# A change to a kernel

A Trainium2 kernel in raw Bass. Each change is traced through the code before it is run; then its result is given, and at the end why.

## The kernel

This version passes the check below. Parts that the changes do not touch are left out, as marked.

~~~python
import concourse.bass as bass
from concourse import mybir
from contextlib import ExitStack
F32 = mybir.dt.float32
R32 = mybir.dt.float32r
U32 = mybir.dt.uint32
I32 = mybir.dt.int32
ALU = mybir.AluOpType
ACT = mybir.ActivationFunctionType
AX = mybir.AxisListType
P = 128
B, T, D = 8, 256, 128
NT = B * T // P
NBLK = 4
TPB = NT // NBLK
BC = TPB * P
E = 8
HC = 4
EPS = 1e-5
TS = P
NTILE = (2 * NT * P + E * (TS - 1)) // TS
NA = -(-NTILE // 2) * 2
SLOTS_BASE = 2 * NT * P
WSLOTS, XSLOTS, PIECES, LAG = 4, 6, 4, 3
PACK = 8
WORDS = -(-NTILE // PACK)
BEHIND = 3
GLU_COLS = 3 * 512 + 2 * HC + 1
MLP_COLS = 2 * 512 + HC + 1
HD, KVH = 64, 4
QW, SINK, WK = 29, 4, 60
QB = -(-T // QW)
KEYS = SINK + WK
ROWS = 4 * QW
LEFT = WK - QW
XAW = LEFT + QB * QW
QPAD = QB * QW
PADS = 8
HIDDEN = -(2.0 ** 126)
ATTN_COLS = 1024 + 256 + 256 + 1024
QCOL, KCOL, VCOL, OCOL = 0, 1024, 1280, 1536
MASKED = -3.0e38
TINY = 1.1754943508222875e-38
KW, VW, RW, CKW, CRW, CVW, RWKV_COLS = 0, 128, 256, 384, 896, 1024, 1536
C_W, C_U, C_RK, C_RV, C_RR, C_CRK, C_CRR, C_G1, C_B1, C_G2, C_B2, N_COLS = range(12)
NEG_INF = -1e38
class Moe:
    def __init__(self, name, gated):
        self.name, self.gated = name, gated
        self.ups = 2 if gated else 1
        self.cols = GLU_COLS if gated else MLP_COLS
        self.bias_lin = self.ups * 512
        self.bias_act = self.bias_lin + HC * (self.ups - 1)
        self.bias_out = self.bias_act + HC
        self.down = self.bias_out + 1
        self.combine_scale = 0.5 if gated else 1.0
        self.func = ACT.Silu if gated else ACT.Gelu
def turns_of(slots, i):
    return len(range(i, NTILE, slots))
def signals_of_one_use(kind, what):
    if kind in ("glu", "mlp"):
        per = {"_up": HC * NTILE, "_act": HC * NTILE, "_hid": HC * NTILE, "_dn": HC * NTILE, "_gT": NTILE, "_xt": NTILE,
               "_yo": NTILE, "_xn_out": 16 * NBLK, "_logits": 1, "_scattered": 16 * NTILE, "_incl": 1, "_offs": 1,
               "_te": 1, "_weights_in": 16 * 3, "_tile_w": NTILE, "_tile_act": NTILE, "_diag": 1, "_rows": 1, "_out_bias": 2, "_onehot": PIECES, "_table": 1, "_idx": 1, "_gap": 1, "_tanh": 1}
        for i in range(XSLOTS):
            per[f"_xg_in{i}"] = 16 * turns_of(XSLOTS, i)
        for b in range(NBLK):
# ... lines 68 to 70 left out
OF_ONE_KIND = ("_act", "_tile_act", "_shared", "_shared_act", "_out_var", "_out_rstd")
class Stage:
    def __init__(self, kind, use, moe_use):
        self.kind, self.use, self.moe_use = kind, use, moe_use
    def shared(self, what):
        return self.kind in ("glu", "mlp") and what not in OF_ONE_KIND
    def __add__(self, what):
        return ("moe" if self.shared(what) else self.kind) + what
    def at(self, what, value):
        return value + (self.moe_use if self.shared(what) else self.use) * signals_of_one_use(self.kind, what)
def later(value):
    return not isinstance(value, int) or value > 0
def build_program(nc, x_in, glu_pack, glu_gate, glu_gate_b, mlp_pack, mlp_gate, mlp_shared, mlp_rows,
                  attn_pack, rwkv_pack, rwkv_cols, out, stages=("glu", "attn", "glu", "mlp", "rwkv", "mlp")):
    ctx = ExitStack()
    with ctx:
        def sb(name, shape, dt=F32):
            return ctx.enter_context(nc.sbuf_tensor(name, shape, dt))
        sems = {}
        def sem(name):
            if name not in sems:
                sems[name] = ctx.enter_context(nc.semaphore(name))
            return sems[name]
# ... lines 94 to 104 left out
        one_minus = sb("one_minus", [P, 5])
        half_u = sb("half_u", [P, 1])
        xn_tok = sb("xn_tok", [P, 2, TPB, D])
        xn_dram = nc.dram_tensor("xn_rows", [NT * P, D], F32)
        v_rows = nc.dram_tensor("v_rows", [2 * NBLK * 2 * XAW, 256], F32)
        y_dram = nc.dram_tensor("y_rows", [2 * NT * P, D], F32)
        banks = [ctx.enter_context(nc.psum_tensor(f"bank{i}", [P, 512], F32)) for i in range(8)]
        TRS = banks[6:8]
        TR = TRS[0]
        YD = [banks[4][:, 0:D], banks[5][:, 0:D]]
        XT = banks[6][:, 0:TS]
        BIAS = banks[2:4]
        OFFS, TOTS, TABLE = banks[4][:, 0:E], banks[4][:, E:2 * E], banks[4][:, 64:64 + NA]
        tri = sb("tri", [P, P])
        ones_sq = sb("ones_sq", [P, P])
        w8 = sb("w8", [P, E])
        not_first = sb("not_first", [P, E, NT])
        iota128 = sb("iota128", [P, P])
        tile_rows = sb("tile_rows", [P, NA])
        tile_at = sb("tile_at", [P, NTILE])
        code = sb("code", [P, 2 * NT])
        gate_raw = {"glu": sb("glu_gate_raw", [P, E]), "mlp": sb("mlp_gate_raw", [P, E])}
        gate_bias = sb("gate_bias", [P, E])
        shared_raw = sb("shared_raw", [P, D + 1])
        shared_row = sb("shared_row", [1, TPB * D])
# ... lines 130 to 141 left out
        upto = sb("upto", [P, E])
        te_cmp = sb("te_cmp", [1, NTILE, E])
        te_f = sb("te_f", [1, WORDS * PACK])
        te_word = sb("te_word", [1, WORDS], F32)
# ... lines 146 to 158 left out
        wo_raw = sb("wo_raw", [P, ATTN_COLS - OCOL])
        ah = sb("attn_hi", [P, OCOL], R32)
        al = sb("attn_lo", [P, OCOL], R32)
        row_at = sb("row_at", [P, 2])
        key_at = sb("key_at", [P, KEYS])
        seen = sb("seen", [P, 3, KEYS])
        def shared_place(*tensors):
            with ExitStack() as place:
                return [place.enter_context(nc.sbuf_tensor(n, s, d)) for n, s, d in tensors]
        eq_a, oh_a, oh_b, xm_tok, xT_sb, all_w, xg, xt, act_ring, hid, yo, y_in, sh_tok, mix_w, cv_w = shared_place(
            ("eq_a", [P, 2 * NT, NA], F32), ("oh_a", [P, 2 * NT, NA], R32), ("oh_b", [P, 2 * NT, P], R32),
            ("xm_tok", [P, NT, D], F32), ("xT_sb", [P, NBLK, BC], F32), ("all_w", [P, E * GLU_COLS], F32),
            ("xg", [P, XSLOTS, D], F32), ("xt", [P, 2, TS], F32), ("act_ring", [P, 4, TS], F32),
            ("hid", [P, 4, TS], F32), ("yo", [P, NTILE, D], F32),
            ("y_in", [P, 2, NT, D], F32), ("sh_tok", [P, NT, D], F32),
            ("mix_w", [P, 2, 1024], F32), ("cv_w", [P, 512], F32))
        xa_h, xa_l, kd, vd, q_sb, k_sb, v_sb, y_sb, scores, probs, probsT, rowmax, rowsum, rowinv, wo_T = shared_place(
            ("xa_hi", [P, BC], R32), ("xa_lo", [P, BC], R32),
            ("kd", [P, 2, 2, XAW], F32), ("vd", [P, 2, TPB, 2, 2, HD], F32),
            ("q_sb", [P, 2, 2 * QB, 2, 4, QW], F32), ("k_sb", [P, 2, 2 * QB, 2, 2, KEYS], F32),
            ("v_sb", [P, 2, 2, QB, 2, P], F32), ("y_sb", [P, 2, 8, QPAD], F32),
            ("scores", [P, 2, 8, KEYS], F32), ("probs", [P, 4, 8, KEYS], F32), ("probsT", [P, 2, 4 * ROWS], F32),
            ("rowmax", [P, 2, 8], F32), ("rowsum", [P, 2, 8], F32), ("rowinv", [P, 4, 8], F32), ("wo_T", [P, BC], F32))
        wt, = shared_place(("weights", [P, WSLOTS, 1024 + 2 * HC], F32))
        out_bias = y_in[:, 1, NT // 2:NT, :].rearrange("p t d -> p (t d)")
        diag = yo[:, NTILE - E:NTILE, :]
        zero_rows = y_in[:, 1, 0:2, :].rearrange("p t d -> p (t d)")
        attn_raw = y_in[:, 0, :, :].rearrange("p t d -> p (t d)")[:, 0:OCOL]
        rwkv_in = y_in[:, 0, :, :].rearrange("p t d -> p (t d)")[:, 0:RWKV_COLS]
        def overlapped(x):
            first = x[:, :, 0:WK]
            return bass.AP(first.tensor, first.offset, [list(first.ap[0]), list(first.ap[1]), [QW, QB], [1, WK]])
        (xa, xb_f, xin, kf, vf, rf, mm, t1, t2, ss, aa, qf, zf, relu, kc, sig, outs) = shared_place(
            ("xa", [P, 2, 2, T + 1], F32), ("xb", [P, 2, 2, T + 1], F32), ("xin", [P, NT, D], F32),
# ... lines 193 to 198 left out
        def prepared(n):
            return n > 0 and order[n][1] == "rwkv" and order[n - 1][1] == "mlp"
        def feeds(n):
            return n + 1 < len(order) and prepared(n + 1)
        def x_done(n):
            return sem("x_loaded") if n < 0 else sem(order[n][0] + "_x_done")
        def x_at(n, blocks):
            return 16 * NBLK if n < 0 else order[n][0].at("_x_done", blocks)
        chain = [0]
        def link(ins):
            chain[0] += 1
            ins.then_inc(sem("dve_chain"), 1)
            nc.vector.wait_ge(sem("dve_chain"), chain[0])
        block = ctx.enter_context(nc.Block())
        def rstd_pool(pool, st, name, n, slot=0):
            pool.wait_ge(sem(st + name + "_var"), st.at(name + "_var", n + 1))
            pool.tensor_tensor(rstd[:, slot, :], var_eps[:, slot, :], neghalf[:, :], ALU.pow).then_inc(
                sem(st + name + "_rstd"), 1)
        def three(pe, dst, w_h, w_l, v_h, v_l, start=True, stop=True):
            nc.tensor.matmul(dst, w_h, v_h, start=start, stop=False)
            nc.tensor.matmul(dst, w_h, v_l, start=False, stop=False)
            return nc.tensor.matmul(dst, w_l, v_h, start=False, stop=stop)
        def moments(v, st, name, src, slot=0):
            for t in range(TPB):
                ins = nc.vector.bn_stats(stats[:, slot, t, :], src(t))
            link(ins)
            for t in range(TPB):
                ins = nc.vector.bn_aggr(meanvar[:, slot, t, :], stats[:, slot, t, :])
            link(ins)
            nc.vector.tensor_scalar_add(var_eps[:, slot, :], meanvar[:, slot, :, 1], EPS).then_inc(
                sem(st + name + "_var"), 1)
        def normalise(v, st, name, src, n, slot=0, dst=None):
            v.wait_ge(sem(st + name + "_rstd"), st.at(name + "_rstd", n + 1))
            dst = dst or (lambda t: xn_tok[:, slot, t, :])
            for t in range(TPB):
                ins = nc.vector.tensor_scalar(dst(t), src(t), meanvar[:, slot, t, 0:1], rstd[:, slot, t:t + 1],
                                              ALU.subtract, ALU.mult)
            return ins
        def layernorm(v, st, name, src, n, dst=None):
            moments(v, st, name, src)
            return normalise(v, st, name, src, n, 0, dst)
        def all_weights(sp, n, st, m):
            pack = (glu_pack if m.gated else mlp_pack).rearrange("p (e c) -> p e c", e=E)
            here = all_w[:, 0:E * m.cols].rearrange("p (e c) -> p e c", e=E)
            up = m.ups * 512
            for first, there, count in ((up, up + 512, m.down - up), (0, 0, up), (m.down, up, 512)):
                sp.dma_start(here[:, :, first:first + count], pack[:, :, there:there + count]).then_inc(
                    sem(st + "_weights_in"), 16)
        def tile_words(eng, st, which=range(WORDS)):
            eng.wait_ge(sem(st + "_te"), st.at("_te", 1))
            return [eng.value_load(te_i[0:1, i:i + 1], min_val=0, max_val=E ** PACK - 1) for i in which]
        def expert(words, j):
            return (words[j // PACK] >> (3 * (j % PACK))) & (E - 1)
        def zero_values(sp):
            sp.wait_ge(sem("zero_rows_set"), 1)
            runs = 2 * NBLK * 2
            for first, count in ((0, LEFT), (LEFT + T, XAW - LEFT - T)):
                sp.dma_start(bass.AP(v_rows, first * 256, [[XAW * 256, runs], [256, count], [1, 256]]),
                             zero_rows[0:runs, :].unsqueeze(1).broadcast_to([runs, count, 256])).then_inc(
                    sem("v_zero"), 16)
        def moe_sp(sp, n, st, m):
# ... lines 260 to 266 left out
            if n == 0:
                zero_values(sp)
            sp.wait_ge(sem(st + "_scattered"), st.at("_scattered", 16 * NTILE))
            if n == 0:
                sp.wait_ge(sem("attn_w_ready"), 2 * OCOL // 512)
# ... lines 272 to 279 left out
        def gather(pool, n, st, m, j):
            slot = j % XSLOTS
            if j >= XSLOTS:
                pool.wait_ge(sem(st + "_gT"), st.at("_gT", j - XSLOTS + 1))
            pool.indirect_dma_start(
                out=xg[:, slot, :], out_offset=None, in_=xn_dram.ap()[:, :],
                in_offset=bass.IndirectOffsetOnAxis(ap=gidx[:, j:j + 1], axis=0)).then_inc(
                sem(st + f"_xg_in{slot}"), 16)
        def scatter(pool, n, st, m, j):
            pool.wait_ge(sem(st + "_yo"), st.at("_yo", j + 1))
            pool.indirect_dma_start(
                out=y_dram.ap()[:, :], out_offset=bass.IndirectOffsetOnAxis(ap=sidx[:, j:j + 1], axis=0),
                in_=yo[:, j, :], in_offset=None, bounds_check=SLOTS_BASE - 1, oob_is_err=False).then_inc(
                sem(st + "_scattered"), 16)
        def attn_weights(pool):
            pool.wait_ge(sem("attn_in"), 16)
            for c in range(OCOL // 512):
                cols = slice(c * 512, (c + 1) * 512)
                pool.tensor_tensor(ah[:, cols], attn_raw[:, cols], one[:, :].broadcast_to([P, 512]),
                                   ALU.mult).then_inc(sem("attn_w_ready"), 1)
                pool.wait_ge(sem("attn_w_ready"), 2 * c + 1)
                pool.tensor_tensor(al[:, cols], attn_raw[:, cols], ah[:, cols].bitcast(F32),
                                   ALU.subtract).then_inc(sem("attn_w_ready"), 1)
        def moe_pool(pool, n, st, m):
# ... lines 304 to 308 left out
            pool.wait_ge(sem(st + "_idx"), st.at("_idx", 1))
            for j in range(XSLOTS):
                gather(pool, n, st, m, j)
            for j in range(NTILE):
                if j + XSLOTS < NTILE:
                    gather(pool, n, st, m, j + XSLOTS)
                if j >= BEHIND:
                    scatter(pool, n, st, m, j - BEHIND)
            for j in range(NTILE - BEHIND, NTILE):
                scatter(pool, n, st, m, j)
            if not m.gated:
                for b in range(NBLK):
                    rstd_pool(pool, st, "_out", b, b % 2)
        def moe_act(act, n, st, m):
            def enter(b):
                act.wait_ge(sem(st + "_xT"), st.at("_xT", b + 1))
                act.activation(xT_sb[:, b, :], TRS[b % 2][:, :], ACT.Copy).then_inc(sem(st + "_xT_sb"), 1)
# ... lines 326 to 328 left out
            act.activation(tanh_gap[:, :], gap[:, :], ACT.Tanh, scale=0.5).then_inc(sem(st + "_tanh"), 1)
            if not m.gated:
                for b in range(NBLK):
                    act.wait_ge(sem(st + "_shared"), st.at("_shared", b + 1))
                    act.activation(sh_tok[:, TPB * b:TPB * (b + 1), :],
                                   banks[b][:, :].rearrange("p (t d) -> p t d", d=D), ACT.Gelu).then_inc(
                        sem(st + "_shared_act"), 1)
            def tile_in(j):
                act.wait_ge(sem(st + "_gT"), st.at("_gT", j + 1))
                if j >= 2:
                    act.wait_ge(sem(st + "_up"), st.at("_up", HC * (j - 1)))
                act.activation(xt[:, j % 2, :], XT, ACT.Copy).then_inc(sem(st + "_xt"), 1)
            def chunk(j, c):
                k = HC * j + c
                act.wait_ge(sem(st + "_up"), st.at("_up", k + 1))
                dst = act_ring if m.gated else hid
                if k >= 4:
                    if m.gated:
                        act.wait_ge(sem(st + "_hid"), st.at("_hid", k - 3))
                    else:
                        act.wait_ge(sem(st + "_dn"), st.at("_dn", k - 3))
                act.activation(dst[:, k % 4, :], banks[k % 4][:, 0:TS], m.func,
                               bias=wt[:, j % WSLOTS, m.bias_act + c:m.bias_act + c + 1]).then_inc(
                    sem(st + ("_act" if m.gated else "_hid")), 1)
            act.wait_ge(sem(st + "_rows"), st.at("_rows", 1))
            for i in range(2):
                act.activation(out_bias[:, 512 * i:512 * i + 512], BIAS[i][:, :], ACT.Copy).then_inc(
                    sem(st + "_out_bias"), 1)
            def tile_weights(j):
                if j >= WSLOTS:
                    act.wait_ge(sem(st + "_hid"), st.at("_hid", HC * (j - WSLOTS + 1)))
                act.activation(wt[:, j % WSLOTS, 0:512], all_w[:, bass.ds(expert(words, j) * m.cols, 512)],
                               ACT.Copy).then_inc(sem(st + "_tile_act"), 1)
            if m.gated:
                words = tile_words(act, st)
                act.wait_ge(sem(st + "_table"), st.at("_table", 1))
                act.wait_ge(sem(st + "_weights_in"), st.at("_weights_in", 16 * 3))
                for j in range(WSLOTS - 1):
                    tile_weights(j)
            tile_in(0)
            for j in range(NTILE):
                chunk(j, 0)
                chunk(j, 1)
                if j + 1 < NTILE:
                    tile_in(j + 1)
                chunk(j, 2)
                if m.gated and j + WSLOTS - 1 < NTILE:
                    tile_weights(j + WSLOTS - 1)
                chunk(j, 3)
        def moe_pe(pe, n, st, m):
            g = "glu" if m.gated else "mlp"
            def enter(b):
                pe.wait_ge(sem(st + "_in_norm"), st.at("_in_norm", b + 1))
                if b >= 2:
                    pe.wait_ge(sem(st + "_xT_sb"), st.at("_xT_sb", b - 1))
                for t in range(TPB):
                    ins = nc.tensor.transpose(TRS[b % 2][:, t * P:(t + 1) * P], xm_tok[:, TPB * b + t, :], ident[:, :])
                ins.then_inc(sem(st + "_xT"), 1)
            def gates(b):
                pe.wait_ge(sem(st + "_xT_sb"), st.at("_xT_sb", b + 1))
                for t in range(TPB):
                    at = (TPB * b + t) * E
                    ins = nc.tensor.matmul(banks[5][:, at:at + E], xT_sb[:, b, t * P:(t + 1) * P], gate_raw[g][:, :],
                                           start=True, stop=True)
                return ins
# ... lines 394 to 401 left out
            ins.then_inc(sem(st + "_logits"), 1)
            if not m.gated:
                for b in range(NBLK):
                    nc.tensor.matmul(banks[b][:, :], ones_sq[0:1, :], shared_row[0:1, :], start=True, stop=False)
                    for t in range(TPB):
                        ins = nc.tensor.matmul(banks[b][:, t * P:(t + 1) * P], xT_sb[:, b, t * P:(t + 1) * P],
                                               shared_raw[:, 0:D], start=False, stop=t == TPB - 1)
                    ins.then_inc(sem(st + "_shared"), 1)
            pe.wait_ge(sem(st + "_incl"), st.at("_incl", 1))
            nc.tensor.matmul(OFFS, tri[:, :], incl[:, :, NT - 1], start=True, stop=True)
            nc.tensor.matmul(TOTS, ones_sq[:, :], incl[:, :, NT - 1], start=True, stop=True).then_inc(
                sem(st + "_offs"), 1)
            words, first = tile_words(pe, st), [0, 0]
            for i in range(PIECES):
                pe.wait_ge(sem(st + "_onehot"), st.at("_onehot", i + 1))
                for q in range(2 * NT // PIECES):
                    u = 2 * NT // PIECES * i + q
                    ins = nc.tensor.matmul(TABLE, oh_b[:, u, :], oh_a[:, u, :], start=u == 0, stop=u == 2 * NT - 1)
            ins.then_inc(sem(st + "_table"), 1)
            pe.wait_ge(sem(st + "_diag"), st.at("_diag", 1))
            if not m.gated:
                pe.wait_ge(sem(st + "_shared_act"), st.at("_shared_act", NBLK))
            for i in range(2):
                ins = nc.tensor.matmul(BIAS[i][:, :], ones_sq[:, :],
                                       diag[:, 4 * i:4 * i + 4, :].rearrange("p e d -> p (e d)"), start=True, stop=True)
            ins.then_inc(sem(st + "_rows"), 1)
            def tile_in(j):
                slot = j % XSLOTS
                pe.wait_ge(sem(st + f"_xg_in{slot}"), st.at(f"_xg_in{slot}", 16 * (j // XSLOTS + 1)))
                if j:
                    pe.wait_ge(sem(st + "_xt"), st.at("_xt", j))
                nc.tensor.transpose(XT, xg[:, slot, :], ident[:, :]).then_inc(sem(st + "_gT"), 1)
            def up(j, c):
                k, slot = HC * j + c, j % WSLOTS
                if c == 0:
                    pe.wait_ge(sem(st + "_xt"), st.at("_xt", j + 1))
                    pe.wait_ge(sem(st + "_tile_w"), st.at("_tile_w", j + 1))
                    if m.gated:
                        pe.wait_ge(sem(st + "_tile_act"), st.at("_tile_act", j + 1))
                if k >= 4:
                    pe.wait_ge(sem(st + "_hid"), st.at("_hid", k - 3))
                elif not m.gated:
                    pe.wait_ge(sem(st + "_shared_act"), st.at("_shared_act", k + 1))
                if m.gated:
                    nc.tensor.matmul(banks[k % 4][:, TS:2 * TS], wt[:, slot, c * P:(c + 1) * P], xt[:, j % 2, :],
                                     start=True, stop=True)
                o = (m.ups - 1) * 512 + c * P
                nc.tensor.matmul(banks[k % 4][:, 0:TS], wt[:, slot, o:o + P], xt[:, j % 2, :],
                                 start=True, stop=True).then_inc(sem(st + "_up"), 1)
            def down(k):
                j, c = k // HC, k % HC
                pe.wait_ge(sem(st + "_hid"), st.at("_hid", k + 1))
                if c == 0 and j >= 2:
                    pe.wait_ge(sem(st + "_yo"), st.at("_yo", j - 1))
                if c == 0:
                    first[j % 2] = pe.snap(expert(words, j) * m.cols + m.down)
                nc.tensor.matmul(YD[j % 2], hid[:, k % 4, :], all_w[:, bass.ds(first[j % 2] + c * P, P)],
                                 start=c == 0, stop=c == HC - 1).then_inc(sem(st + "_dn"), 1)
            tile_in(0)
            for j in range(NTILE):
                for c in range(HC):
                    up(j, c)
                    k = HC * j + c - LAG
                    if k >= 0:
                        down(k)
                    if c == 1 and j + 1 < NTILE:
                        tile_in(j + 1)
            for k in range(HC * NTILE - LAG, HC * NTILE):
                down(k)
        def moe_dve(v, n, st, m):
            def tokens(b):
                return lambda t: x_tok[:, TPB * b + t, :]
            def enter_moments(b):
                v.wait_ge(x_done(n - 1), x_at(n - 1, b + 1))
                moments(v, st, "_in", tokens(b), b % 2)
            def enter_norm(b):
                normalise(v, st, "_in", tokens(b), b, b % 2, lambda t: xm_tok[:, TPB * b + t, :]).then_inc(
                    sem(st + "_in_norm"), 1)
# ... lines 480 to 485 left out
            def by_token(x):
                return x.unsqueeze(1).broadcast_to(wide)
            weights8 = w8[:, :].unsqueeze(2).broadcast_to(wide)
            v.wait_ge(sem(st + "_logits"), st.at("_logits", 1))
            lg = banks[5][:, 0:NT * E].rearrange("p (t e) -> p e t", e=E)
            if m.gated:
                link(nc.vector.tensor_tensor(logits[:, :, :], lg, gate_bias[:, :].unsqueeze(2).broadcast_to(wide),
                                             ALU.add))
# ... lines 494 to 536 left out
            link(nc.vector.tensor_scalar(pos_a[:, :], pos_i[:, :], -P, None, ALU.bitwise_and))
            per = 2 * NT // PIECES
            for i in range(PIECES):
                us = slice(i * per, (i + 1) * per)
                hi, lo = [P, per, NA], [P, per, P]
# ... lines 542 to 549 left out
            spread = [P, E, D]
            biases = all_w[:, 0:E * m.cols].rearrange("p (e c) -> p e c", e=E)[:, :, m.bias_out:m.bias_out + 1]
            nc.vector.tensor_tensor(diag, ident[:, :].unsqueeze(1).broadcast_to(spread), biases.broadcast_to(spread),
                                    ALU.mult).then_inc(sem(st + "_diag"), 1)
# ... lines 554 to 559 left out
            link(nc.vector.tensor_scalar(w_tok[:, 1, :], tanh_gap[:, :], -s, s, ALU.mult, ALU.add))
            if not m.gated:
                for b in range(NBLK):
                    tb = slice(TPB * b, TPB * (b + 1))
                    v.wait_ge(sem(st + "_shared_act"), st.at("_shared_act", b + 1))
                    nc.vector.tensor_scalar_mul(sh_tok[:, tb, :], sh_tok[:, tb, :], 0.5)
                    link(nc.vector.tensor_tensor(x_tok[:, tb, :], x_tok[:, tb, :],
                                                 half_beta[:, :].unsqueeze(1).broadcast_to([P, TPB, D]), ALU.add))
            def chunk(j, c):
                if not m.gated:
                    return
                k = HC * j + c
                v.wait_ge(sem(st + "_act"), st.at("_act", k + 1))
                if k >= 4:
                    v.wait_ge(sem(st + "_dn"), st.at("_dn", k - 3))
                nc.vector.scalar_tensor_tensor(
                    hid[:, k % 4, :], banks[k % 4][:, TS:2 * TS],
                    wt[:, j % WSLOTS, m.bias_lin + c:m.bias_lin + c + 1],
                    act_ring[:, k % 4, :], ALU.add, ALU.mult).then_inc(sem(st + "_hid"), 1)
            def tile_weights(j):
                slot = j % WSLOTS
                if j >= WSLOTS:
                    v.wait_ge(sem(st + "_hid"), st.at("_hid", HC * (j - WSLOTS + 1)))
                first = v.snap(expert(words, j) * m.cols)
                lo, hi = 512 * (m.ups - 1), m.bias_out
                nc.vector.tensor_copy(wt[:, slot, lo:hi], all_w[:, bass.ds(first + lo, hi - lo)]).then_inc(
                    sem(st + "_tile_w"), 1)
            def tile_out(j):
                v.wait_ge(sem(st + "_dn"), st.at("_dn", HC * (j + 1)))
                nc.vector.tensor_tensor(yo[:, j, :], YD[j % 2], out_bias[:, bass.ds(expert(words, j) * D, D)],
                                        ALU.add).then_inc(sem(st + "_yo"), 1)
            for j in range(WSLOTS - 1):
                tile_weights(j)
            words += tile_words(v, st, range(1, WORDS))
            v.wait_ge(sem(st + "_out_bias"), st.at("_out_bias", 2))
            for j in range(NTILE):
                for c in range(HC):
                    chunk(j, c)
                    if c == HC - 1 and j:
                        tile_out(j - 1)
                    if c == 0 and j + WSLOTS - 1 < NTILE:
                        tile_weights(j + WSLOTS - 1)
                if feeds(n) and 8 <= j < 8 + 11:
                    rwkv_weight(j - 8)
            tile_out(NTILE - 1)
            def mixed(b):
                v.wait_ge(sem(st + f"_y_in0{b}"), st.at(f"_y_in0{b}", 16))
                v.wait_ge(sem(st + f"_y_in1{b}"), st.at(f"_y_in1{b}", 16))
                for k in range(2):
                    for t in range(TPB * b, TPB * (b + 1)):
                        onto = x_tok if m.gated else sh_tok
                        ins = nc.vector.scalar_tensor_tensor(onto[:, t, :], y_in[:, k, t, :], w_tok[:, k, t:t + 1],
                                                             onto[:, t, :], ALU.mult, ALU.add)
                    if k == 0:
                        link(ins)
                return ins
            if m.gated:
                for b in range(NBLK):
                    mixed(b).then_inc(x_done(n), 1)
                return
            def out_moments(b):
                link(mixed(b))
                moments(v, st, "_out", lambda t: sh_tok[:, TPB * b + t, :], b % 2)
            def out_norm(b):
                tb = slice(TPB * b, TPB * (b + 1))
                spread = [P, TPB, D]
                link(normalise(v, st, "_out", lambda t: sh_tok[:, TPB * b + t, :], b, b % 2,
                               lambda t: sh_tok[:, TPB * b + t, :]))
                link(nc.vector.tensor_tensor(sh_tok[:, tb, :], sh_tok[:, tb, :],
                                             half_gamma[:, :].unsqueeze(1).broadcast_to(spread), ALU.mult))
                nc.vector.tensor_tensor(x_tok[:, tb, :], x_tok[:, tb, :], sh_tok[:, tb, :], ALU.add).then_inc(
                    x_done(n), 1)
# ... lines 632 to 636 left out
        def attn_items(i):
            return ((), (), ("V0", "V1"), ("K0", "K1"), ("Q0", "Q1"), ("Q2", "Q3"), ("Q4", "Q5"), ("Q6",), ("Q7",))
        ITEMS = [x for slot in attn_items(0) for x in slot]
        NI = len(ITEMS)
        def evacuated(number, by_dve):
            whole, rest = divmod(number, NI)
            mine = [x[0] == "K" if by_dve else x[0] != "K" for x in ITEMS]
            return whole * sum(mine) + sum(mine[:rest])
        PAIRS = NBLK * QB
        VG = 3
        def v_windows(i, s, h, first, count, width, step):
            at = ((h * NBLK + i) * 2 + s) * XAW + first
            return bass.AP(v_rows, at * 256, [[256, width], [step * 256, count], [1, 256]])
# ... lines 650 to 683 left out
            def normal(u):
                pool.wait_ge(sem(st + "_rowinv"), st.at("_rowinv", u + 1))
                pr = probs[0:ROWS, u % 4, :, :]
                pool.tensor_tensor(pr, pr, rowinv[0:ROWS, u % 4, :].unsqueeze(2).broadcast_to([ROWS, 8, KEYS]),
                                   ALU.mult).then_inc(sem(st + "_probs"), 1)
# ... lines 689 to 697 left out
            def enter(i):
                act.wait_ge(sem(st + "_xT"), st.at("_xT", i + 1))
                if i:
                    act.wait_ge(sem(st + "_proj"), st.at("_proj", NI * i))
                act.activation(xa_h[:, :], banks[7][:, :], ACT.Copy).then_inc(sem(st + "_xh"), 1)
# ... lines 703 to 723 left out
            def exponent(u):
                act.wait_ge(sem(st + "_centred"), st.at("_centred", u + 1))
                if u >= 4:
                    act.wait_ge(sem(st + "_probsT"), st.at("_probsT", u - 3))
                act.activation(probs[0:ROWS, u % 4, :, :], scores[0:ROWS, u % 2, :, :], ACT.Exp).then_inc(
                    sem(st + "_exp"), 1)
            def turned(u):
                act.wait_ge(sem(st + "_probsT"), st.at("_probsT", u + 1))
                if u >= 2:
                    act.wait_ge(sem(st + "_y"), st.at("_y", u - 1))
                act.activation(probsT[:, u % 2, :], banks[2 + u % 2][:, 0:4 * ROWS], ACT.Copy).then_inc(
                    sem(st + "_probsT_read"), 1)
            def mixed(u):
                i, q = u // QB, u % QB
                act.wait_ge(sem(st + "_y"), st.at("_y", u + 1))
                if q == 0 and i:
                    act.wait_ge(sem(st + "_wo_T"), st.at("_wo_T", i))
                act.activation(y_sb[:, :, :, q * QW:(q + 1) * QW].rearrange("p s j w -> p (s j) w"),
                               banks[4][:, 0:4 * ROWS].rearrange("p (g w) -> p g w", w=QW), ACT.Copy).then_inc(
                    sem(st + "_y_read"), 1)
            def leave(i):
                act.wait_ge(sem(st + "_wo_T"), st.at("_wo_T", i + 1))
                act.activation(wo_T[:, :], banks[7][:, :], ACT.Copy).then_inc(sem(st + "_wo_T_read"), 1)
# ... lines 747 to 886 left out
            def enter(i):
                v.wait_ge(x_done(n - 1), x_at(n - 1, i + 1))
                if i >= 2:
                    v.wait_ge(sem(st + "_xT"), st.at("_xT", i - 1))
                moments(v, st, "_in", lambda t: x_tok[:, TPB * i + t, :])
                normalise(v, st, "_in", lambda t: x_tok[:, TPB * i + t, :], i, 0,
                          lambda t: xn_tok[:, i % 2, t, :]).then_inc(sem(st + "_in_norm"), 1)
            def low(i):
                v.wait_ge(sem(st + "_xh"), st.at("_xh", i + 1))
                nc.vector.tensor_tensor(xa_l[:, :], banks[7][:, :], xa_h[:, :].bitcast(F32), ALU.subtract).then_inc(
                    sem(st + "_xl"), 1)
# ... lines 898 to 918 left out
            def clear_keys(par, h):
                nc.vector.memset(k_sb[HD * (1 - h):HD * (2 - h), par, :, :, h, :], 0.0).then_inc(sem(st + "_k_pad"), 1)
# ... lines 921 to 930 left out
            def sums(u):
                v.wait_ge(sem(st + "_exp"), st.at("_exp", u + 1))
                link(nc.vector.tensor_reduce(rowsum[0:ROWS, u % 2, :], probs[0:ROWS, u % 4, :, :], AX.X, ALU.add))
                link(nc.vector.tensor_scalar_max(rowsum[0:ROWS, u % 2, :], rowsum[0:ROWS, u % 2, :], TINY))
                if u >= 4:
                    v.wait_ge(sem(st + "_probs"), st.at("_probs", u - 3))
                nc.vector.reciprocal(rowinv[0:ROWS, u % 4, :], rowsum[0:ROWS, u % 2, :]).then_inc(sem(st + "_rowinv"), 1)
            def leave(i):
                v.wait_ge(sem(st + "_wo"), st.at("_wo", i + 1))
                xb = x_tok[:, TPB * i:TPB * (i + 1), :]
                nc.vector.tensor_tensor(xb, xb, banks[7][:, :].rearrange("p (t d) -> p t d", d=D),
                                        ALU.add).then_inc(x_done(n), 1)
# ... lines 943 to 972 left out
        def rwkv_raw(sp):
            sp.dma_start(rwkv_in, rwkv_pack).then_inc(sem("rwkv_in"), 16)
        def rwkv_weight(i):
            nc.vector.wait_ge(sem("rwkv_in"), 16)
            if i < 10:
                side, j = divmod(i, 5)
                lo, hi = ((KW, VW), (VW, RW), (RW, CKW), (CKW, CRW), (CRW, CVW))[j]
                scale = mix_cols[:, C_RK + j:C_RK + j + 1] if side == 0 else one_minus[:, j:j + 1]
                ins = nc.vector.tensor_scalar_mul(mix_w[:, side, lo:hi], rwkv_in[:, lo:hi], scale)
            else:
                ins = nc.vector.tensor_scalar_mul(cv_w[:, :], rwkv_in[:, CVW:RWKV_COLS], 0.5)
            ins.then_inc(sem("rwkv_w_ready"), 1)
        def rwkv_sp(sp, n, st, m):
            if not prepared(n):
                if n:
                    sp.wait_ge(x_done(n - 1), x_at(n - 1, NBLK))
                rwkv_raw(sp)
        def seqs(b):
            return slice(2 * b, 2 * b + 2)
        def two(ap):
            return ap.rearrange("p (s t) -> p s t", s=2)
# ... lines 994 to 996 left out
            def first_powers(b):
                pool.wait_ge(sem(st + "_in_var"), st.at("_in_var", b + 1))
                pool.tensor_tensor(rstd2[:, b % 2, :, :], var2[:, b % 2, :, :],
                                   neghalf[:, :].unsqueeze(1).broadcast_to([P, 2, TPB]), ALU.pow).then_inc(
                    sem(st + "_in_rstd"), 1)
            def residual(b):
                pool.wait_ge(sem(st + "_in_rstd"), st.at("_in_rstd", b + 1))
                for t in range(TPB):
                    ins = pool.tensor_scalar(xin[:, TPB * b + t, :], x_tok[:, TPB * b + t, :], meanvar[:, b % 2, t, 0:1],
                                             rstd2[:, b % 2, 0, t:t + 1], ALU.subtract, ALU.mult)
                ins.then_inc(sem(st + "_xin"), 1)
            def sum_and_difference(b):
                pool.wait_ge(sem(st + "_aa"), st.at("_aa", b + 1))
                pool.tensor_tensor(zf[:, seqs(b), :], vf[:, seqs(b), :], aa[:, seqs(b), 0:T], ALU.subtract)
                pool.tensor_tensor(vf[:, seqs(b), :], vf[:, seqs(b), :], aa[:, seqs(b), 0:T], ALU.add).then_inc(
                    sem(st + "_va"), 1)
            def second_power(b):
                rstd_pool(pool, st, "_ln2", b, 2)
            def outer_residual(b):
                pool.wait_ge(sem(st + "_x1"), st.at("_x1", b + 1))
                xb, x1 = x_tok[:, TPB * b:TPB * (b + 1), :], xin[:, TPB * b:TPB * (b + 1), :]
                pool.tensor_tensor(xb, xb, x1, ALU.add).then_inc(sem(st + "_x_x1"), 1)
# ... lines 1019 to 1030 left out
        def rwkv_act(act, n, st, m):
            def enter(b):
                act.wait_ge(sem(st + "_xaT"), st.at("_xaT", b + 1))
                if b >= 2:
                    act.wait_ge(sem(st + "_kvr"), st.at("_kvr", 3 * (b - 1)))
                act.activation(xa[:, b % 2, :, 1:T + 1], two(banks[6][:, :]), ACT.Identity, scale=mix_cols[:, C_G1:C_G1 + 1],
                               bias=mix_cols[:, C_B1:C_B1 + 1]).then_inc(sem(st + "_xa"), 1)
            def take(b, j):
                dst, scale = ((kf, 1.0), (vf, 0.25), (rf, 1.0))[j]
                act.wait_ge(sem(st + "_kvr"), st.at("_kvr", 3 * b + j + 1))
                act.activation(dst[:, seqs(b), :], two(banks[j][:, :]), ACT.Copy, scale=scale).then_inc(
                    sem(st + "_kvr_read"), 1)
            def decays(b, r):
                act.wait_ge(sem(st + "_clip"), st.at("_clip", CLIPS.index((b, r)) + 1))
                act.activation(t1[:, seqs(b), :], t1[:, seqs(b), :], ACT.Exp, scale=-1.0)
                act.activation(t2[:, seqs(b), :], t2[:, seqs(b), :], ACT.Exp).then_inc(sem(st + f"_decay{r}"), 1)
            def log_sum(b):
                act.wait_ge(sem(st + "_ss"), st.at("_ss", b + 1))
                act.activation(qf[:, seqs(b), :], ss[:, seqs(b), 0:T], ACT.Ln).then_inc(sem(st + "_ln_ss"), 1)
            def shares(b):
                act.wait_ge(sem(st + "_clip"), st.at("_clip", CLIPS.index((b, 1)) + 1))
                act.activation(qf[:, seqs(b), :], kf[:, seqs(b), :], ACT.Tanh, scale=0.5, bias=half_u[:, :]).then_inc(
                    sem(st + "_q"), 1)
            def gate(b):
                act.wait_ge(sem(st + "_kvr_read"), st.at("_kvr_read", 3 * b + 3))
                act.activation(rf[:, seqs(b), :], rf[:, seqs(b), :], ACT.Tanh, scale=0.5).then_inc(sem(st + "_gate"), 1)
            def second(b):
                act.wait_ge(sem(st + "_xbT"), st.at("_xbT", b + 1))
                if b >= 2:
                    act.wait_ge(sem(st + "_ck"), st.at("_ck", HC * (b - 1)))
                act.activation(xb_f[:, b % 2, :, 1:T + 1], two(banks[6][:, :]), ACT.Identity,
                               scale=mix_cols[:, C_G2:C_G2 + 1], bias=mix_cols[:, C_B2:C_B2 + 1]).then_inc(
                    sem(st + "_xb"), 1)
            def squares(b, c):
                k = HC * b + c
                act.wait_ge(sem(st + "_ck"), st.at("_ck", k + 1))
                act.activation(relu[:, k % 2, :], banks[3 + k % 2][:, :], ACT.Relu).then_inc(sem(st + "_relu"), 1)
                if k >= 4:
                    act.wait_ge(sem(st + "_cv"), st.at("_cv", k - 3))
                act.wait_ge(sem(st + "_relu"), st.at("_relu", k + 1))
                act.activation(kc[:, k % 4, :], relu[:, k % 2, :], ACT.Square).then_inc(sem(st + "_kc"), 1)
            def out_gate(b):
                act.wait_ge(sem(st + "_cr"), st.at("_cr", b + 1))
                if b >= 2:
                    act.wait_ge(sem(st + "_out"), st.at("_out", b - 1))
                act.activation(sig[:, b % 2, :], banks[2][:, :], ACT.Tanh, scale=0.5).then_inc(sem(st + "_sig"), 1)
# ... lines 1077 to 1136 left out
        def rwkv_pe(pe, n, st, m):
            def shifted(dst, cols, x):
                nc.tensor.matmul(dst, mix_w[:, 0, cols], x[:, :, 1:T + 1], start=True, stop=False)
                return nc.tensor.matmul(dst, mix_w[:, 1, cols], x[:, :, 0:T], start=False, stop=True)
            def turned(dst, src):
                for t in range(TPB):
                    ins = nc.tensor.transpose(dst[:, t * P:(t + 1) * P], src(t), ident[:, :])
                return ins
            def enter(b):
                pe.wait_ge(sem(st + "_ln1_norm"), st.at("_ln1_norm", b + 1))
                if b:
                    pe.wait_ge(sem(st + "_xa"), st.at("_xa", b))
                turned(banks[6], lambda t: xn_tok[:, 0, t, :]).then_inc(sem(st + "_xaT"), 1)
            def project(b, j):
                pe.wait_ge(sem(st + "_xa"), st.at("_xa", b + 1))
                if b:
                    pe.wait_ge(sem(st + "_kvr_read"), st.at("_kvr_read", 3 * (b - 1) + j + 1))
                c = (KW, VW, RW)[j]
                shifted(banks[j][:, :], slice(c, c + P), xa[:, b % 2, :, :]).then_inc(sem(st + "_kvr"), 1)
            def back(b):
                pe.wait_ge(sem(st + "_z"), st.at("_z", b + 1))
                if b:
                    pe.wait_ge(sem(st + "_x1"), st.at("_x1", b))
                turned(banks[7], lambda t: zf[:, 2 * b + t // 2, t % 2 * P:(t % 2 + 1) * P]).then_inc(
                    sem(st + "_zT"), 1)
            def second(b):
                pe.wait_ge(sem(st + "_ln2_norm"), st.at("_ln2_norm", b + 1))
                if b == 0:
                    pe.wait_ge(sem(st + "_xa"), st.at("_xa", NBLK))
                else:
                    pe.wait_ge(sem(st + "_xb"), st.at("_xb", b))
                turned(banks[6], lambda t: xn_tok[:, 1, t, :]).then_inc(sem(st + "_xbT"), 1)
            def up(b, c):
                k = HC * b + c
                pe.wait_ge(sem(st + "_xb"), st.at("_xb", b + 1))
                if k >= 2:
                    pe.wait_ge(sem(st + "_relu"), st.at("_relu", k - 1))
                shifted(banks[3 + k % 2][:, :], slice(CKW + c * P, CKW + (c + 1) * P), xb_f[:, b % 2, :, :]).then_inc(
                    sem(st + "_ck"), 1)
# ... lines 1176 to 1187 left out
            def down(b, c):
                k = HC * b + c
                pe.wait_ge(sem(st + "_kc"), st.at("_kc", k + 1))
                if c == 0 and b:
                    pe.wait_ge(sem(st + "_out"), st.at("_out", b))
                for t in range(TPB):
                    ins = nc.tensor.matmul(banks[5][:, t * P:(t + 1) * P], kc[:, k % 4, t * P:(t + 1) * P],
                                           cv_w[:, c * P:(c + 1) * P], start=c == 0 and t == 0,
                                           stop=c == HC - 1 and t == TPB - 1)
                ins.then_inc(sem(st + "_cv"), 1)
# ... lines 1198 to 1233 left out
        CLIPS = [(0, 0), (1, 0), (0, 1), (2, 0), (1, 1), (3, 0), (2, 1), (3, 1)]
        def rwkv_dve(v, n, st, m):
# ... lines 1236 to 1258 left out
            def clips(b):
                gap = kf[:, seqs(b), :]
                nc.vector.tensor_scalar_max(t1[:, seqs(b), :], gap, 0.0)
                nc.vector.tensor_scalar_min(t2[:, seqs(b), :], gap, 0.0).then_inc(sem(st + "_clip"), 1)
# ... lines 1263 to 1271 left out
            def sums(b):
                v.wait_ge(sem(st + "_decay0"), st.at("_decay0", b + 1))
                for s in range(2 * b, 2 * b + 2):
                    ins = nc.vector.tensor_tensor_scan(ss[:, s, 1:T + 1], t1[:, s, :], t2[:, s, :], 1.0, ALU.mult, ALU.add)
                ins.then_inc(sem(st + "_ss"), 1)
            def gaps(b):
                v.wait_ge(sem(st + "_ln_ss"), st.at("_ln_ss", b + 1))
                link(nc.vector.tensor_tensor(kf[:, seqs(b), :], kf[:, seqs(b), :], qf[:, seqs(b), :], ALU.subtract))
                clips(b)
            def mixes(b):
                v.wait_ge(sem(st + "_decay1"), st.at("_decay1", b + 1))
                v.wait_ge(sem(st + "_kvr_read"), st.at("_kvr_read", 3 * b + 2))
                link(nc.vector.tensor_tensor(t2[:, seqs(b), :], t2[:, seqs(b), :], vf[:, seqs(b), :], ALU.mult))
                for s in range(2 * b, 2 * b + 2):
                    ins = nc.vector.tensor_tensor_scan(aa[:, s, 1:T + 1], t1[:, s, :], t2[:, s, :], 0.0, ALU.mult, ALU.add)
                ins.then_inc(sem(st + "_aa"), 1)
            def gated(b):
                z = zf[:, seqs(b), :]
                v.wait_ge(sem(st + "_q"), st.at("_q", b + 1))
                v.wait_ge(sem(st + "_va"), st.at("_va", b + 1))
                link(nc.vector.tensor_tensor(z, z, qf[:, seqs(b), :], ALU.mult))
                link(nc.vector.tensor_tensor(z, z, vf[:, seqs(b), :], ALU.add))
                v.wait_ge(sem(st + "_gate"), st.at("_gate", b + 1))
                nc.vector.scalar_tensor_tensor(z, rf[:, seqs(b), :], 1.0, z, ALU.add, ALU.mult).then_inc(sem(st + "_z"), 1)
            def first_sum(b):
                v.wait_ge(sem(st + "_zT"), st.at("_zT", b + 1))
                v.wait_ge(sem(st + "_xin"), st.at("_xin", b + 1))
                x1 = xin[:, TPB * b:TPB * (b + 1), :]
                nc.vector.tensor_tensor(x1, x1, banks[7][:, :].rearrange("p (t d) -> p t d", d=D), ALU.add).then_inc(
                    sem(st + "_x1"), 1)
                v.wait_ge(sem(st + "_x1"), st.at("_x1", b + 1))
                moments(v, st, "_ln2", lambda t: xin[:, TPB * b + t, :], 2)
            def second_norm(b):
                if b:
                    v.wait_ge(sem(st + "_xbT"), st.at("_xbT", b))
                normalise(v, st, "_ln2", lambda t: xin[:, TPB * b + t, :], b, 2,
                          lambda t: xn_tok[:, 1, t, :]).then_inc(sem(st + "_ln2_norm"), 1)
            def leave(b):
                v.wait_ge(sem(st + "_cv"), st.at("_cv", HC * (b + 1)))
                v.wait_ge(sem(st + "_sig"), st.at("_sig", b + 1))
                nc.vector.scalar_tensor_tensor(outs[:, b % 2, :], sig[:, b % 2, :], 1.0, banks[5][:, :], ALU.add,
# ... lines 1313 to 1361 left out
        GLU, MLP = Moe("glu", True), Moe("mlp", False)
# ... lines 1363 to 1423 left out
        def _(act):
            for n, (st, kind) in enumerate(order):
                parts[kind][3](act, n, st, parts[kind][0])
        @block.tensor
        def _(pe):
            pe.wait_ge(sem("ident_set"), 1)
            for n, (st, kind) in enumerate(order):
                parts[kind][4](pe, n, st, parts[kind][0])
# ... lines 1432 to 1468 left out
    def a(name):
        return np.ascontiguousarray(np.asarray(i[name]))
    def col(v):
        return v.reshape(-1, 128).T
    def pack(ups, down, biases):
        per = []
        for e in range(E):
            down_e = down[e].reshape(HC, 128, 128).transpose(1, 0, 2).reshape(128, 512)
            per.append(np.concatenate([u[e] for u in ups] + [down_e] + [col(b[e]) for b in biases], axis=1))
        return np.ascontiguousarray(np.concatenate(per, axis=1))
# ... lines 1479 to 1495 left out
def kernel(**inputs):
    import concourse.bacc as bacc
    from concourse.bass_utils import run_bass_kernel_spmd
    nc = bacc.Bacc("TRN2", target_bir_lowering=False, num_devices=1)
    arrays = _layout(inputs)
    args = [nc.dram_tensor(n, x.shape, mybir.dt.from_np(x.dtype), kind="ExternalInput").ap()
            for n, x in arrays.items()]
    args.append(nc.dram_tensor("out", (B, T, D), F32, kind="ExternalOutput").ap())
    build_program(nc, *args)
    return run_bass_kernel_spmd(nc, [arrays], core_ids=[0]).results[0]["out"]
~~~

## The check

Each version is built for the chip and then run in the instruction-level simulator with its race detector on. The run must end, and the outputs must be finite and agree with the reference within bounds. A version can fail by a data race, a semaphore race, a deadlock, NaN or inf, wrong values, a read of memory that it has not written, or a refusal by the build. The simulator fills memory that was never written with NaN and refuses most reads of bytes that still belong to an earlier tile.

## Change 1, to the kernel above

~~~diff
--- before.py
+++ after.py
@@ -21,7 +21,8 @@
 NTILE = (2 * NT * P + E * (TS - 1)) // TS
 NA = -(-NTILE // 2) * 2
 SLOTS_BASE = 2 * NT * P
-WSLOTS, XSLOTS, PIECES, LAG = 4, 6, 4, 3
+WSLOTS, XSLOTS, PIECES, LAG = 4, 6, 4, 6
+RING = 8
 PACK = 8
 WORDS = -(-NTILE // PACK)
 BEHIND = 3
@@ -114,6 +115,9 @@
         YD = [banks[4][:, 0:D], banks[5][:, 0:D]]
         XT = banks[6][:, 0:TS]
         BIAS = banks[2:4]
+        def up_place(k, half):
+            at = (k // 4 % 2 * 2 + half) * TS
+            return banks[k % 4][:, at:at + TS]
         OFFS, TOTS, TABLE = banks[4][:, 0:E], banks[4][:, E:2 * E], banks[4][:, 64:64 + NA]
         tri = sb("tri", [P, P])
         ones_sq = sb("ones_sq", [P, P])
@@ -168,8 +172,8 @@
         eq_a, oh_a, oh_b, xm_tok, xT_sb, all_w, xg, xt, act_ring, hid, yo, y_in, sh_tok, mix_w, cv_w = shared_place(
             ("eq_a", [P, 2 * NT, NA], F32), ("oh_a", [P, 2 * NT, NA], R32), ("oh_b", [P, 2 * NT, P], R32),
             ("xm_tok", [P, NT, D], F32), ("xT_sb", [P, NBLK, BC], F32), ("all_w", [P, E * GLU_COLS], F32),
-            ("xg", [P, XSLOTS, D], F32), ("xt", [P, 2, TS], F32), ("act_ring", [P, 4, TS], F32),
-            ("hid", [P, 4, TS], F32), ("yo", [P, NTILE, D], F32),
+            ("xg", [P, XSLOTS, D], F32), ("xt", [P, 2, TS], F32), ("act_ring", [P, RING, TS], F32),
+            ("hid", [P, RING, TS], F32), ("yo", [P, NTILE, D], F32),
             ("y_in", [P, 2, NT, D], F32), ("sh_tok", [P, NT, D], F32),
             ("mix_w", [P, 2, 1024], F32), ("cv_w", [P, 512], F32))
         xa_h, xa_l, kd, vd, q_sb, k_sb, v_sb, y_sb, scores, probs, probsT, rowmax, rowsum, rowinv, wo_T = shared_place(
@@ -342,12 +346,12 @@
                 k = HC * j + c
                 act.wait_ge(sem(st + "_up"), st.at("_up", k + 1))
                 dst = act_ring if m.gated else hid
-                if k >= 4:
+                if k >= RING:
                     if m.gated:
-                        act.wait_ge(sem(st + "_hid"), st.at("_hid", k - 3))
+                        act.wait_ge(sem(st + "_hid"), st.at("_hid", k - RING + 1))
                     else:
-                        act.wait_ge(sem(st + "_dn"), st.at("_dn", k - 3))
-                act.activation(dst[:, k % 4, :], banks[k % 4][:, 0:TS], m.func,
+                        act.wait_ge(sem(st + "_dn"), st.at("_dn", k - RING + 1))
+                act.activation(dst[:, k % RING, :], up_place(k, 0), m.func,
                                bias=wt[:, j % WSLOTS, m.bias_act + c:m.bias_act + c + 1]).then_inc(
                     sem(st + ("_act" if m.gated else "_hid")), 1)
             act.wait_ge(sem(st + "_rows"), st.at("_rows", 1))
@@ -368,9 +372,9 @@
             tile_in(0)
             for j in range(NTILE):
                 chunk(j, 0)
-                chunk(j, 1)
                 if j + 1 < NTILE:
                     tile_in(j + 1)
+                chunk(j, 1)
                 chunk(j, 2)
                 if m.gated and j + WSLOTS - 1 < NTILE:
                     tile_weights(j + WSLOTS - 1)
@@ -438,15 +442,13 @@
                     pe.wait_ge(sem(st + "_tile_w"), st.at("_tile_w", j + 1))
                     if m.gated:
                         pe.wait_ge(sem(st + "_tile_act"), st.at("_tile_act", j + 1))
-                if k >= 4:
-                    pe.wait_ge(sem(st + "_hid"), st.at("_hid", k - 3))
-                elif not m.gated:
-                    pe.wait_ge(sem(st + "_shared_act"), st.at("_shared_act", k + 1))
+                if k >= RING:
+                    pe.wait_ge(sem(st + "_hid"), st.at("_hid", k - RING + 1))
                 if m.gated:
-                    nc.tensor.matmul(banks[k % 4][:, TS:2 * TS], wt[:, slot, c * P:(c + 1) * P], xt[:, j % 2, :],
+                    nc.tensor.matmul(up_place(k, 1), wt[:, slot, c * P:(c + 1) * P], xt[:, j % 2, :],
                                      start=True, stop=True)
                 o = (m.ups - 1) * 512 + c * P
-                nc.tensor.matmul(banks[k % 4][:, 0:TS], wt[:, slot, o:o + P], xt[:, j % 2, :],
+                nc.tensor.matmul(up_place(k, 0), wt[:, slot, o:o + P], xt[:, j % 2, :],
                                  start=True, stop=True).then_inc(sem(st + "_up"), 1)
             def down(k):
                 j, c = k // HC, k % HC
@@ -455,7 +457,7 @@
                     pe.wait_ge(sem(st + "_yo"), st.at("_yo", j - 1))
                 if c == 0:
                     first[j % 2] = pe.snap(expert(words, j) * m.cols + m.down)
-                nc.tensor.matmul(YD[j % 2], hid[:, k % 4, :], all_w[:, bass.ds(first[j % 2] + c * P, P)],
+                nc.tensor.matmul(YD[j % 2], hid[:, k % RING, :], all_w[:, bass.ds(first[j % 2] + c * P, P)],
                                  start=c == 0, stop=c == HC - 1).then_inc(sem(st + "_dn"), 1)
             tile_in(0)
             for j in range(NTILE):
@@ -464,7 +466,7 @@
                     k = HC * j + c - LAG
                     if k >= 0:
                         down(k)
-                    if c == 1 and j + 1 < NTILE:
+                    if c == 0 and j + 1 < NTILE:
                         tile_in(j + 1)
             for k in range(HC * NTILE - LAG, HC * NTILE):
                 down(k)
@@ -570,12 +572,12 @@
                     return
                 k = HC * j + c
                 v.wait_ge(sem(st + "_act"), st.at("_act", k + 1))
-                if k >= 4:
-                    v.wait_ge(sem(st + "_dn"), st.at("_dn", k - 3))
+                if k >= RING:
+                    v.wait_ge(sem(st + "_dn"), st.at("_dn", k - RING + 1))
                 nc.vector.scalar_tensor_tensor(
-                    hid[:, k % 4, :], banks[k % 4][:, TS:2 * TS],
+                    hid[:, k % RING, :], up_place(k, 1),
                     wt[:, j % WSLOTS, m.bias_lin + c:m.bias_lin + c + 1],
-                    act_ring[:, k % 4, :], ALU.add, ALU.mult).then_inc(sem(st + "_hid"), 1)
+                    act_ring[:, k % RING, :], ALU.add, ALU.mult).then_inc(sem(st + "_hid"), 1)
             def tile_weights(j):
                 slot = j % WSLOTS
                 if j >= WSLOTS:
@@ -595,12 +597,13 @@
             for j in range(NTILE):
                 for c in range(HC):
                     chunk(j, c)
-                    if c == HC - 1 and j:
-                        tile_out(j - 1)
+                    if c == 1 and j >= 2:
+                        tile_out(j - 2)
                     if c == 0 and j + WSLOTS - 1 < NTILE:
                         tile_weights(j + WSLOTS - 1)
                 if feeds(n) and 8 <= j < 8 + 11:
                     rwkv_weight(j - 8)
+            tile_out(NTILE - 2)
             tile_out(NTILE - 1)
             def mixed(b):
                 v.wait_ge(sem(st + f"_y_in0{b}"), st.at(f"_y_in0{b}", 16))
~~~

### Trace

1. Hunks in order.
 - Constants: LAG goes from 3 to 6, and RING = 8 is new.
 - New `up_place(k, half)`: bank `k % 4`, columns `(k // 4 % 2 * 2 + half) * 128`.
 - `act_ring` and `hid` grow from 4 to 8 slots.
 - ACT `chunk`: its waits move from k-3 to k-7, it reads `up_place(k, 0)`, and its ring index becomes k % 8.
 - ACT loop: `tile_in(j + 1)` moves ahead of `chunk(j, 1)`.
 - PE `up`: the `_hid` wait moves from k-3 to k-7 and starts at k = 8; the `_shared_act` wait is dropped; outputs go to `up_place`.
 - PE `down`: reads `hid[k % 8]`. PE loop: `tile_in` moves to c == 0.
 - DVE `chunk`: the `_dn` wait is at k-7, and the operands are `up_place(k, 1)` and the 8-slot rings.
 - DVE loop: `tile_out(j - 2)` at c == 1, with two tile_out calls at the end.

2. Space and moved addresses. NT = 16, NTILE = 5112 // 128 = 39, NA = 40. Each ring grows 2048 bytes per partition. The first shared place sums as 5120+5120+16384+8192+8192+49440+3072+1024+4096+4096+19968+16384+8192+8192+2048 = 159520 bytes, against 155424 before. The attention place is 2048+2048+4672+8192+33408+36864+36864+16704+4096+8192+3712+64+64+128+2048 = 159104. Beside that place the net growth is at most 416 bytes. The other allocations are partly left out, so the total cannot be formed. `yo`, `y_in`, `sh_tok`, `mix_w` and `cv_w` move up by 4096 bytes. `mix_w` must survive into rwkv; its offset rises to 149280, away from the rwkv tensors placed from the same base. `weights` (16512 bytes) still covers only the one-hot area. No fault shows.

3. Byte placement in PSUM. k = 0: bank 0, columns 0:128 (half 0) and 128:256 (half 1). k = 4: bank 0, columns 256:384 and 384:512. k = 8: back to 0:256. Each output is 512 bytes and stays in one bank. Reuse of the same bytes is at distance 8: `up(8)` waits `_hid` >= 1, the end of chunk 0 on DVE (glu) or ACT (mlp). In glu, hid 0 follows act 0 through DVE's `_act` wait, so both readers of those bytes are finished. Byte overlap closes.

4. SBUF rings. Glu ACT chunk 8 writes `act_ring[0]` after `_hid` >= 1, so its DVE reader is done. DVE chunk 8 writes `hid[0]` after `_dn` >= 1, so down(0) has read it. Mlp ACT chunk 8 waits `_dn` >= 1 likewise. These close.

5. Does the dropped `_shared_act` wait expose banks 0 to 3 in mlp? PE still runs `pe.wait_ge(sem(st + "_shared_act"), st.at("_shared_act", NBLK))` before the BIAS matmuls, so all four Gelu reads are finished. Banks 2 and 3 also hold BIAS, read by the two out_bias copies. up(0) waits `_xt` >= 1, signalled by an ACT copy that comes after those two on ACT's strict FIFO queue. Closed.

6. Could the moved tile_in deadlock or overwrite? PE, j = 0: up(0), tile_in(1) waits `_xt` >= 1, up(1). ACT: tile_in(0), chunk 0, tile_in(1) waits `_gT` >= 2, chunk 1. No cycle. Middle, j = 10: PE does up(40), down(34), tile_in(11) waiting `_xt` >= 11; ACT has already done tile_in(10). ACT tile_in(11) waits `_up` >= 40, so every reader of xt slot 1 (tile 9) is finished. Last, j = 38: no further tile_in. Closed.

7. tile_out. DVE at j = 2, after chunk 9: tile_out(0) waits `_dn` >= 4. down(3) is issued right after up(9), and chunk 9 needs up(9) anyway. down(8) follows up(14) and waits `_yo` >= 1, met at DVE chunk 9. Middle j = 10: tile_out(8) needs `_dn` >= 36, and down(35) follows up(41). At the end down(150) to down(155) drain; down(152) waits `_yo` >= 37, which is tile_out(36), issued at j = 38, c = 1. Then tile_out(37) and tile_out(38) run: all 39 signals arrive. In mlp, DVE's tile_weights(j + 3) waits `_hid` >= 4j, which ACT reaches with downs no later than 4j-8. No cycle.

8. Weight slots: tile_weights(j + 3) replaces tile j-1 after `_hid` >= 4j, so its ups and bias reads are finished. This is unaffected.

9. Can PE write a bank while another engine reads it? Disjoint columns do not settle this. The Trainium skill's PSUM page says two different engines on the same bank and quadrant collide even at disjoint columns, and it makes software guard by bank. Take k = 4 in glu: `if k >= RING` is false, so up(4) has no `_hid` wait. Its c == 0 waits are `_xt` >= 2, `_tile_w` >= 2 and `_tile_act` >= 2. `_xt` >= 2 now follows ACT chunk 0 in ACT's queue, so ACT's read of bank 0 is done. DVE chunk 0 reads `up_place(0, 1)` in bank 0 and signals only `_hid` 1. `_tile_w` >= 2 is met by weight copies made before any DVE chunk. PE has issued no down yet (4-6 < 0). Nothing orders DVE's read of bank 0 against up(4)'s write.

10. Could the delayed downs supply the order later? Before up(k), the newest issued down is k-7, whose `_hid` wait proves hid k-7 only. For k = 12, down(5) proves chunk 5, while the same-bank reader is chunk 8. Up(13) has no `_xt` wait either, and ACT chunk 9 may be reading bank 1. The hole stays open through k = 155. In mlp, up(5) writes bank 1 with no wait, while ACT chunk 1 may read bank 1.

11. The two readers have the same gap. ACT chunk 5 reads bank 1 and needs only `_up` >= 6; its `_hid` wait starts at k = 8. DVE chunk 1 may read bank 1 then. The old `_hid` >= k-3 wait in `up` was what kept each bank with one user at a time.

12. Forecast: deadlock, ring reuse and aliasing all close. The fault met first is the bank 0 conflict of up(4) against DVE chunk 0 in the first glu stage, or its neighbours at k = 5 to 7. No semaphore path orders them, and a race detector that covers PSUM banks should report it. The remaining doubt is whether the detector treats disjoint columns of one bank as a conflict.

Verdict before the run: it fails with a data race (chance of passing: 14 in 100).

### Result

The version failed with a data race.

~~~text
PsumBankConflict: PSUM bank conflict (core 0): PE WRITE(bank0) and the earlier DVE READ(bank0) both use PSUM bank 0, partitions 0-31, and nothing orders them: the earlier instruction is DVE instruction #141 and engine PE is only synchronized with DVE instructions through #139.
Prior Instruction I-16258 : DVE TensorScalarPtr wait:S[glu_act]>=1 out=[dt.float32@hid_set:[[1024, 128], [1, 128]]] in=[dt.float32@bank0_set+128:[[512, 128], [1, 128]], dt.float32@weights_set+1024:[[4128, 128], [1, 1]], dt.float32@act_ring_set:[[1024, 128], [1, 128]]] op0=AluOpType.add reverse0=False op1=AluOpType.mult reverse1=False apply_transpose=False is_tensor_scalar_addr=False is_scalar_tensor_tensor=True is_tensor_tensor_scan=False negate_second_output=False  update:S[moe_hid]++1
Current Instruction I-5854 :  PE Matmult wait:S[glu_tile_act]>=2 out=[dt.float32@bank0_set+384:[[512, 128], [1, 128]]] in=[dt.float32@xt_set+128:[[256, 128], [1, 128]], dt.float32@weights_set+1032:[[4128, 128], [1, 128]]] start_tensor_calc=True stop_tensor_calc=True tile_size=(128, 128) tile_position=(0, 0) 
~~~

## Trying a fix

Step 9 found it: PE's write at bank0 +384 is `up(4)`, the earlier DVE read at +128 is chunk 0. `_hid` >= k - 3 before every `up` from k = 4 frees the bank of both readers, also closing steps 10 and 11; rings and LAG stay.

~~~diff
--- before.py
+++ after.py
@@ -443,6 +443,6 @@
                     if m.gated:
                         pe.wait_ge(sem(st + "_tile_act"), st.at("_tile_act", j + 1))
-                if k >= RING:
-                    pe.wait_ge(sem(st + "_hid"), st.at("_hid", k - RING + 1))
+                if k >= 4:
+                    pe.wait_ge(sem(st + "_hid"), st.at("_hid", k - 3))
                 if m.gated:
                     nc.tensor.matmul(up_place(k, 1), wt[:, slot, c * P:(c + 1) * P], xt[:, j % 2, :],
~~~

Chunk k-4 is the last user of bank k % 4, and its `_hid` signal follows both readers in glu and the ACT read in mlp. No wait cycle arises: chunk k-4 needs `_dn` >= k-11, while PE has issued k-6 downs before `up(k)`. Space is unchanged. The remaining risk is the moved `yo`, `y_in` and `mix_w`, whose ordering against other stages rests partly on left-out lines. A pass is likely. Chance of passing: 87 in 100.

The patched version passed the check.

The run confirms that the bank conflict is gone and the program ends with right values; the patched version was not run on a chip. This is a cure: every `up` from k = 4 follows the bank's last chunk. It gives up any PE run-ahead past four chunks, so the upper columns from `up_place` add none, while the rings, LAG = 6 and the later `tile_out` stay. LAG = 3 would also order it, through `down(k - 4)`, but takes back the deferred downs.

## Why change 1 failed

The rule is from the Trainium skill's PSUM page: two engines on one bank and quadrant must be ordered, even at disjoint columns. Before the change two things gave that order: the wait in `up`, and LAG = 3, which put `down(k - 4)`, with its wait for the same chunk, ahead of `up(k)`. A chip would be harmed if the accesses overlap in time: the page reports `PSUM_COLLISION` and wrong read data (this kernel: not run).

The trace in hindsight. The verdict was right, and steps 9 and 10 decided it. Recounted: 159520 and 159104 bytes, down(35) after up(41), and `_yo` >= 37 at down(152) all hold. Step 2 places `mix_w` away from the rwkv tensors although part of their shapes is left out; the patched version keeps RING = 8 and so that layout, and passes. The result settles step 12's doubt: the detector does count disjoint columns of one bank as a conflict. Step 11's gap, ACT chunk 5 beside DVE chunk 1, is also closed, since up(5) now waits for `_hid` >= 2. Step 11's last sentence credits the old wait in `up` alone; with LAG = 3 the `_hid` wait in `down(k - 4)` gave the same order.

To carry over. When a ring is deepened by packing more PSUM results into different columns of the same banks, check that each access, read or write, is ordered against every other engine's accesses to that bank and quadrant, directly or through other waits, and not merely against those to the same columns.
